# A change to a kernel

A Trainium2 kernel in raw Bass for eight cores. Each change is traced through the code before it is run; then its result is given, and at the end why.

## The inputs

From the reference program:

~~~python
kernel_name = 'mk_vit_tower_postln_d1_tok_img768_r4_0d0924'
~~~

The reference program's inputs, by name, type and shape, before any split over the cores:

~~~text
x: float32 [64, 3, 96, 96]
L0_tok_w: float32 [192, 3, 16, 16]
L0_tok_b: float32 [192]
L0_attn_ln_w: float32 [192]
L0_attn_ln_b: float32 [192]
L0_attn_mf_in_w: float32 [768, 192]
L0_attn_mf_conv_w: float32 [384, 4]
L0_attn_mf_conv_b: float32 [384]
L0_attn_mf_xproj_w: float32 [44, 384]
L0_attn_mf_dt_w: float32 [384, 12]
L0_attn_mf_dt_b: float32 [384]
L0_attn_mf_A_log: float32 [384, 16]
L0_attn_mf_D: float32 [384]
L0_attn_mf_out_w: float32 [192, 384]
L0_attn_mb_in_w: float32 [768, 192]
L0_attn_mb_conv_w: float32 [384, 4]
L0_attn_mb_conv_b: float32 [384]
L0_attn_mb_xproj_w: float32 [44, 384]
L0_attn_mb_dt_w: float32 [384, 12]
L0_attn_mb_dt_b: float32 [384]
L0_attn_mb_A_log: float32 [384, 16]
L0_attn_mb_D: float32 [384]
L0_attn_mb_out_w: float32 [192, 384]
L0_attn_proj_w: float32 [192, 384]
L0_attn_proj_b: float32 [192]
L0_ffn_phi: float32 [192, 64, 1]
L0_ffn_scale: float32 [1]
L0_ffn_w1: float32 [64, 192, 768]
L0_ffn_b1: float32 [64, 768]
L0_ffn_w2: float32 [64, 768, 192]
L0_ffn_b2: float32 [64, 192]
~~~

## The kernel

This version passes the check below. Parts that the changes do not touch are left out, as marked.

~~~python
import concourse.bass as bass
from concourse import mybir
from contextlib import ExitStack
F32, BF16 = mybir.dt.float32, mybir.dt.bfloat16
ALU = mybir.AluOpType
ACT = mybir.ActivationFunctionType
AX = mybir.AxisListType
CORES = 8
ALL_IMAGES, COLORS, SIDE, PATCH = 64, 3, 96, 16
GRID = SIDE // PATCH
M = GRID * GRID
IMAGES = ALL_IMAGES // CORES
T = IMAGES * M
PIXELS = COLORS * PATCH * PATCH
KC = PIXELS // 128
PIECE_TOKENS = (T, 252, 504, 504, 504, 252)
PIECES, PIECE = len(PIECE_TOKENS), max(PIECE_TOKENS)
PIECE_AT = [KC * sum(PIECE_TOKENS[:p]) for p in range(PIECES + 1)]
assert PIECE_AT[-1] == CORES * KC * T
REST_RING = 3
HALVES = 2
D = 192
DH = D // 2
DI = 2 * D
CH = DI // 128
W = CH * T
HALF = W // 2
C_ROWS, DECAYS, FLOWS = 3, 3, 4
NS, DR = 16, 12
BC = 2 * NS
SPLIT = 3 * BC
XD = SPLIT + DR
BLK = 2 * M
NBLK = T // BLK
EXPERTS, HID = 64, 768
HC = HID // 128
PAIRS = EXPERTS // 2
FOURS = EXPERTS // 4
W1_COLS = 3 * HID
W2_COLS = 2 * HC * D
PAIR_COLS = W1_COLS + W2_COLS
# ... lines 42 to 49 stand in the diff
BANK = 512
PACK128 = {"conv_w": 2 * CH * 4, "conv_b": 2 * CH, "dt_b": 2 * CH, "d_skip": 2 * CH, "a_log": 2 * CH * NS}
PACK96 = {"in_wT": 4 * 2 * DI, "phi": 2 * EXPERTS, "ln_w": 2, "ln_b": 2}
PACKOUT = {"out_w": 4 * DI, "proj_wT": 4 * D}
class Tally:
    def __init__(self, sem):
        self.sem, self.n = sem, 0
    def add(self, instruction):
        instruction.then_inc(self.sem, 1)
        self.n += 1
        return self.n
    def settle(self, engine, instruction):
        engine.wait_ge(self.sem, self.add(instruction))
def allocate(nc, stack, buffers, shapes, dtype=F32):
    for name, shape in shapes.items():
        buffers[name] = stack.enter_context(nc.sbuf_tensor(name, shape, dtype))[:]
def semaphores(nc, stack, names):
    return [stack.enter_context(nc.semaphore(name)) for name in names.split()]
def bank(mem, k, cols=BANK, rows=128, off=0):
    return mem.psum[0:rows, k * BANK + off:k * BANK + off + cols]
def two_banks(mem, k, cols, rows=128):
    return mem.psum[0:rows, k * BANK:(k + 2) * BANK].rearrange("p (a t) -> p a t", a=2)[:, :, 0:cols]
def parts(packed, layout):
    out, at = {}, 0
    for name, cols in layout.items():
# ... lines 75 to 77 left out
def row_stats(nc, mem, ve, rows_of, made=None, first=1):
# ... lines 79 to 81 left out
        last = nc.vector.bn_stats(mem.stats[:, i, :], rows_of(i))
    return last
def layernorm_scale(nc, mem, ve, chain, var_ready):
    for i in range(NBLK):
        last = nc.vector.bn_aggr(mem.moments[:, i, :], mem.stats[:, i, :])
    chain.settle(ve, last)
    nc.vector.tensor_scalar(mem.rstd, mem.moments[:, :, 1], 1e-5, None, ALU.add).then_inc(var_ready, 1)
def normalise(nc, mem, ve, chain, rows_in, rows_out, std_ready, count, normed):
    ve.wait_ge(std_ready, count)
    chain.settle(ve, nc.vector.reciprocal(mem.rstd, mem.rstd))
    for i in range(NBLK):
        step = nc.vector.tensor_scalar(rows_out(i), rows_in(i), mem.moments[:, i, 0:1], mem.rstd[:, i:i + 1],
                                       ALU.subtract, ALU.mult)
        if i % 2 == 1:
            step.then_inc(normed, 1)
def upper_halves(tile):
    return tile.bitcast(BF16).rearrange("p (n h) -> p n h", h=2)[:, :, 1]
def hold_clock(nc, mem, k, count):
    for _ in range(count):
        nc.tensor.transpose(bank(mem, k, 128), mem.ident, mem.ident)
def load_w1(engine, mem, w, pair, loaded):
    slot = pair % W1_SLOTS
    engine.dma_start(mem.w1_slots[slot], w["experts"][pair][:, 0:W1_COLS]).then_inc(loaded.w1[slot], 16)
# ... lines 105 to 110 stand in the diff
def patch_stage(nc, mem, w, loaded):
    with ExitStack() as stack:
        (w_loaded, row_loaded, ident_steps, prep, turned_w, kept_w, ws_made, ws_kept, rest_made, low_made, acc_made, sized, reduced, own_used, chain_sem, spread, top, quantised, var_ready, std_ready, normed, cols_made,
         cols_kept, mixed, mix_kept, squared, phi_sums, phi_root, a_exp) = semaphores(
            nc, stack, " ".join("p_" + x for x in (
# ... lines 116 to 118 left out
        x_loaded = semaphores(nc, stack, " ".join(f"p_x_loaded{p}" for p in range(PIECES)))
        tok_loaded = semaphores(nc, stack, "p_tok_loaded0 p_tok_loaded1")
# ... lines 121 to 127 left out
        def chunk_cols(p, half=None):
            step = KC // HALVES
            return slice(0, KC * tokens(p)) if half is None else slice(half * step * tokens(p), (half + 1) * step * tokens(p))
        def high(p, half=None):
            return upper_halves(mem.x[p][:, chunk_cols(p, half)])
        def rest(p, half=None):
            return mem.x_rest[p % REST_RING][:, chunk_cols(p, half)]
        def middle(p, half=None):
            return upper_halves(rest(p, half))
        def low(p, half=None):
# ... lines 138 to 140 left out
        def features(p):
            at = 2 + 2 * ((p - 1) % 3)
# ... lines 143 to 146 left out
        with nc.Block() as block:
            @block.sync
            def _(sp):
# ... lines 150 to 154 left out
                for p in range(1, PIECES):
                    cols = slice(PIECE_AT[p] - PIECE_AT[1], PIECE_AT[p + 1] - PIECE_AT[1])
# ... lines 157 to 160 left out
            def _(pool):
                step = Tally(ident_steps)
# ... lines 163 to 175 left out
            def _(act):
# ... lines 177 to 188 left out
                for p in range(1, PIECES):
# ... lines 190 to 192 left out
                    for k, (of, to) in enumerate(zip(features(p), sizes(p))):
                        step = nc.scalar.activation(to, of, ACT.Abs, bias=mem.tok_ab[:, k:k + 1], scale=mem.wq_scale[:, k:k + 1])
# ... lines 195 to 211 left out
            def _(ve):
                chain = Tally(chain_sem)
                def split(p):
                    ve.wait_ge(x_loaded[p], 16)
                    if p >= REST_RING:
                        ve.wait_ge(acc_made, p - REST_RING + 1)
                    for half in range(HALVES):
                        raw = mem.x[p][:, chunk_cols(p, half)]
                        nc.vector.tensor_tensor(rest(p, half), raw, high(p, half), ALU.subtract).then_inc(rest_made, 1)
                    for half in range(HALVES):
                        ve.wait_ge(rest_made, HALVES * p + half + 1)
                        nc.vector.tensor_tensor(low(p, half), rest(p, half), middle(p, half), ALU.subtract).then_inc(low_made, 1)
                def own_features():
                    ve.wait_ge(acc_made, 1)
                    ve.wait_ge(ws_kept, 1)
                    for k in range(2):
                        at = chain.add(nc.vector.tensor_tensor(mem.h[:, 2 * k:2 * k + 2, :], token_rows(k),
# ... lines 229 to 239 left out
                for half in range(2):
                    raw, peak, scale, inverse = mem.tok_raw[:, half], *(x[:, half:half + 1] for x in (mem.wq_max, mem.wq_scale, mem.wq_inv))
# ... lines 242 to 279 left out
            def _(pe):
# ... lines 281 to 305 left out
                def own_tokens(x, kind):
                    for kc in range(KC):
                        for i in range(NBLK):
                            last = nc.tensor.matmul(token_rows(i // 2)[:, i % 2], x[:, kc, i * BLK:(i + 1) * BLK], mem.tok_wT[:, kc, :],
                                                    start=kind == 0 and kc == 0 and i % 2 == 0, stop=kind == 2 and kc == KC - 1,
                                                    skip_group_check=True)
# ... lines 312 to 361 left out
Y_BANK, B_BANK, C_BANK, IN_BANK = (0, 6), 2, 3, 4
# ... lines 363 to 372 left out
def mixer_stage(nc, mem, w, loaded):
    with ExitStack() as stack:
# ... lines 375 to 390 left out
        def chunk(tile, c):
            return tile[:, c * T:(c + 1) * T]
# ... lines 393 to 406 left out
        def half(tile, a):
            return tile[:, a * HALF:(a + 1) * HALF]
# ... lines 409 to 419 left out
        with nc.Block() as block:
            @block.sync
            def _(sp):
                for pair in range(EARLY):
                    load_pair(sp, mem, w, pair, loaded)
                load_w1(sp, mem, w, SLOTS, loaded)
                sp.wait_ge(lazy_made, len(LAZY))
                for pair in range(EARLY, EARLY + MIDDLE):
# ... lines 428 to 433 stand in the diff
                    if kind in "uz":
                        col = (c + (CH if kind == "z" else 0)) * 128
                        for part in range(2):
                            at = (2 * d + part) * 2 * DI + col
                            last = nc.tensor.matmul(out, mem.in_wT[:, at:at + 128], mem.hT[:, part, :], start=part == 0, stop=part == 1)
                    elif kind == "xd":
                        pe.wait_ge(silu_done, (d + 1) * CH)
                        for k in range(CH):
                            at = (d * CH + k) * XD
# ... lines 443 to 457 left out
                def spread_b(u):
                    d, n = divmod(u, NS)
                    pe.wait_ge(split_ready, d + 1)
                    if u >= 1:
                        pe.wait_ge(in_made, u)
# ... lines 463 to 481 left out
                def add_y(u):
                    d, n = divmod(u, NS)
                    pe.wait_ge(z_made, u + 1)
                    for a in range(2):
                        last = nc.tensor.matmul(bank(mem, Y_BANK[d] + a, HALF), mem.ident, half(flow(u), a), start=n == 0, stop=n == NS - 1,
                                                skip_group_check=True)
                        if n == NS - 1:
                            last.then_inc(y_whole, 1)
                    if n < NS - 1:
                        last.then_inc(y_added, 1)
                def add_chunk(u):
# ... lines 493 to 495 left out
                    else:
                        pe.wait_ge(gated, 2 + c)
                    for k in range(CH):
# ... lines 499 to 503 left out
                        for a in range(2):
                            low, high = max(c * T, a * HALF), min((c + 1) * T, (a + 1) * HALF)
                            if low < high:
                                at = k * T - c * T
                                last = nc.tensor.matmul(bank(mem, Y_BANK[1] + a, high - low, 128, low - a * HALF), mem.ident,
                                                        flow(u)[:, at + low:at + high], start=False, stop=c == a + 1 and k == CH - 1, skip_group_check=True)
# ... lines 510 to 516 stand in the diff
                def out_product(d, c, i):
                    pe.wait_ge(gated, 3 + c if d == 1 else 1 if c == 0 else 2)
                    step = nc.tensor.matmul(out_psum(i), mem.gated[d][:, c * T + i * BLK:c * T + (i + 1) * BLK],
                                            mem.mix_wT[:, d, c, :], start=False,
                                            stop=d == 1 and c == CH - 1, skip_group_check=True)
# ... lines 522 to 568 left out
                for c in range(1, CH):
                    for i in range(NBLK):
                        step = out_product(1, c, i)
# ... lines 572 to 574 left out
            def _(act):
                def start_conv(d, c):
                    act.wait_ge(made, job("u", d, c) + 1)
                    nc.scalar.activation(chunk(mem.u[d], c), bank(mem, job_bank("u", d, c), T), ACT.Identity,
                                         bias=mem.conv_b[:, d * CH + c:d * CH + c + 1],
                                         scale=mem.conv_w[:, (d * CH + c) * 4 + 3:(d * CH + c) * 4 + 4]).then_inc(conv_started, 1)
                def silu_channel(d, c):
                    act.wait_ge(conv_done, d * CH + c + 1)
                    nc.scalar.activation(chunk(mem.u[d], c), chunk(mem.u[d], c), ACT.Silu).then_inc(silu_done, 1)
                def silu_gate(d, c):
                    if (d, c) == (0, 0):
                        act.wait_ge(made, job("z", 0, 0) + 1)
                        nc.scalar.activation(chunk(mem.gate[0], 0), bank(mem, job_bank("z", 0, 0), T), ACT.Silu).then_inc(act_freed, 1)
                    else:
                        act.wait_ge(lazy_made, lazy("z", d, c) + 1)
                        nc.scalar.activation(chunk(mem.gate[d], c), lazy_bank("z", d, c), ACT.Silu).then_inc(lazy_freed, 1)
                def keep_z(c):
                    act.wait_ge(lazy_made, lazy("z", 1, c) + 1)
                    act.wait_ge(less_error, 1)
                    nc.scalar.activation(chunk(mem.gate[1], c), lazy_bank("z", 1, c), ACT.Copy).then_inc(lazy_freed, 1)
                def silu_kept():
                    act.wait_ge(lazy_freed, len(LAZY))
                    nc.scalar.activation(mem.gate[1], mem.gate[1], ACT.Silu).then_inc(gate1_ready, 1)
                def keep_xd(d):
# ... lines 599 to 602 left out
                        act.wait_ge(lazy_made, lazy("xd", 1, 0) + 1)
                        xd_psum = lazy_bank("xd", 1, 0)[0:XD]
                    nc.scalar.activation(mem.xd[d][SPLIT:XD], xd_psum[SPLIT:XD], ACT.Copy).then_inc(xd_kept, 1)
                    nc.scalar.activation(mem.split[d], xd_psum[0:SPLIT], ACT.Copy).then_inc(high_kept, 1)
                    if d == 1:
# ... lines 608 to 614 stand in the diff
                    nc.scalar.activation(chunk(t_exp[0], c), bank(mem, job_bank("dt", 0, c), T), ACT.Abs,
                                         bias=mem.dt_b[:, c:c + 1]).then_inc(act_freed, 1)
                def size_and_rest(c):
                    act.wait_ge(lazy_made, lazy("dt", 1, c) + 1)
                    dt_psum, bias = lazy_bank("dt", 1, c), mem.dt_b[:, CH + c:CH + c + 1]
                    nc.scalar.activation(chunk(t_exp[1], c), dt_psum, ACT.Abs, bias=bias).then_inc(sized, 1)
                    nc.scalar.activation(chunk(mem.dt[1], c), dt_psum, ACT.Relu, bias=bias).then_inc(lazy_freed, 1)
                def exp_sizes(d):
# ... lines 623 to 626 left out
                    nc.scalar.activation(t_exp[d], t_exp[d], ACT.Exp, scale=-1.0).then_inc(exp_done, 1)
# ... lines 628 to 633 left out
                def decay(u):
# ... lines 635 to 641 left out
                    for k in range(CH):
                        c, state = (k, n) if u < WHOLE_UNITS else (u - WHOLE_UNITS, WHOLE_UNITS - NS + k)
                        at = (d * CH + c) * NS + state
# ... lines 645 to 771 left out
            def _(ve):
                chain, tap = Tally(ve_chain), Tally(tap_chain)
                def taps(d):
                    tap_at = [0] * CH
                    for c, k in ((0, 1), (0, 2), (1, 1), (0, 3), (1, 2), (2, 1), (1, 3), (2, 2), (2, 3)):
# ... lines 777 to 782 left out
                        at = (d * CH + c) * 4 + 3 - k
                        step = nc.vector.scalar_tensor_tensor(tile[:, :, now], raw[:, :, then], mem.conv_w[:, at:at + 1],
# ... lines 785 to 791 left out
                def split_rest():
                    ve.wait_ge(high_kept, 1)
                    nc.vector.tensor_tensor(mem.xd[0][0:SPLIT], bank(mem, job_bank("xd", 0, 0), T, SPLIT), mem.split[0],
                                            ALU.subtract).then_inc(ve_freed, 1)
                def rest_of_size(c):
                    ve.wait_ge(act_freed, freed(job("dt", 0, c), "a"))
                    nc.vector.tensor_scalar(chunk(mem.dt[0], c), bank(mem, job_bank("dt", 0, c), T), mem.dt_b[:, c:c + 1], 0.0,
                                            ALU.add, ALU.max).then_inc(ve_freed, 1)
                def steps():
                    ve.wait_ge(exp_done, 1)
                    nc.vector.tensor_scalar(t_one[0], t_exp[0], 1.0, None, ALU.add).then_inc(one_made, 1)
# ... lines 803 to 807 left out
                    nc.vector.tensor_tensor(mem.dt[0], mem.dt[0], t_log[0], ALU.add).then_inc(dt0_ready, 1)
                    ve.wait_ge(split_ready, 1)
                    ve.wait_ge(dt0_ready, 1)
                    nc.vector.tensor_tensor(mem.dtu[0], mem.dt[0], mem.u[0], ALU.mult).then_inc(dtu0_ready, 1)
                def state_in(u):
# ... lines 813 to 817 left out
                    ve.wait_ge(b_made, min(u, WHOLE_UNITS) + 1)
                    if u < WHOLE_UNITS:
                        source, row = chunks(mem.dtu[d]), bank(mem, B_BANK, T).unsqueeze(1).broadcast_to([128, CH, T])
                    else:
# ... lines 822 to 828 stand in the diff
                        if n == NS - 1:
# ... lines 830 to 835 stand in the diff
                                                 ALU.mult, ALU.add).then_inc(scanned, 1)
                def gate(a):
                    ve.wait_ge(y_whole, a + 1)
                    ve.wait_ge(lazy_freed, lazy("z", 0, CH - 1) + 1)
                    nc.vector.tensor_tensor(half(mem.gated[0], a), bank(mem, Y_BANK[0] + a, HALF), half(mem.gate[0], a), ALU.mult).then_inc(gated, 1)
                def gate_chunk(c):
                    ve.wait_ge(y_whole, 2 + c + 1)
                    ve.wait_ge(gate1_ready, 1)
                    if c == 1:
                        tail = HALF - T
                        y = mem.psum[:, Y_BANK[1] * BANK + T:Y_BANK[1] * BANK + T + 2 * (BANK - T)].rearrange("p (a t) -> p a t", a=2)[:, :, 0:tail]
                        gate, out = (chunk(x[1], c).rearrange("p (a t) -> p a t", a=2) for x in (mem.gate, mem.gated))
                    else:
                        y = bank(mem, Y_BANK[1] + c // 2, T, 128, 0 if c == 0 else 2 * T - HALF)
                        gate, out = chunk(mem.gate[1], c), chunk(mem.gated[1], c)
                    nc.vector.tensor_tensor(out, y, gate, ALU.mult).then_inc(gated, 1)
# ... lines 852 to 867 left out
                for k in range(1, CH):
                    tile = chunk(flow(UNITS - 1), k)
                    nc.vector.tensor_tensor(tile, tile, chunk(mem.last_c, k), ALU.mult).then_inc(last_z_made, 1)
# ... lines 871 to 875 left out
C_TURNED_BANK = 7
def lay_wide(nc, mem, pairs):
    wide = bank(mem, 2, NBLK * 2 * EXPERTS).rearrange("p (a e i n) -> p e n a i", a=NBLK, e=2, i=2)
    for e in range(2):
        last = nc.vector.tensor_copy(mem.xs[:, pairs, 2 * e, e * IMAGES:(e + 1) * IMAGES].rearrange("p n (a i) -> p n a i", i=2), wide[:, e, pairs])
    return last
def lay_narrow(nc, mem, pairs):
    narrow = bank(mem, 3, NBLK * EXPERTS).rearrange("p (a i n) -> p n a i", a=NBLK, i=2)
    for e in range(2):
        half = slice(e * 64, (e + 1) * 64)
# ... lines 886 to 912 stand in the diff
                step.settle(pool, nc.gpsimd.memset(mem.mask[:, 0:1], 0.0))
                step.settle(pool, nc.gpsimd.memset(mem.mask[0:M, 0:1], 1.0))
                step.settle(pool, nc.gpsimd.tensor_scalar(mem.mask[:, 1:2], mem.mask[:, 0:1], -1.0, 1.0, ALU.mult, ALU.add))
                step.settle(pool, nc.gpsimd.memset(mem.owner4, 0.0))
# ... lines 917 to 922 left out
            def _(ve):
                chain = Tally(chain_sem)
                layernorm_scale(nc, mem, ve, chain, var_ready)
                ve.wait_ge(std_ready, 1)
                chain.settle(ve, nc.vector.scalar_tensor_tensor(mem.norm, mem.rstd, 1e-12, mem.norm, ALU.mult, ALU.max))
                chain.settle(ve, nc.vector.reciprocal(mem.norm, mem.norm))
                for i in range(NBLK):
                    nc.vector.tensor_scalar(mem.xn[:, i, :], sums(mem, i), mem.moments[:, i, 0:1], mem.norm[:, i:i + 1],
                                            ALU.subtract, ALU.mult).then_inc(xn_ready, 1)
# ... lines 932 to 935 left out
                last.then_inc(normed, 1)
                lT = lT_psum.rearrange("p (b t) -> p b t", t=M)
                eT = mem.eT.rearrange("p (b t) -> p b t", t=M)
                over_tokens = mem.tok_stat.unsqueeze(2).broadcast_to([EXPERTS, IMAGES, M])
                over_slots = mem.slot_stat.unsqueeze(2).broadcast_to([BLK, NBLK, EXPERTS])
                ve.wait_ge(l_made, 1)
# ... lines 942 to 964 stand in the diff
                nc.scalar.activation(mem.norm, mem.moments[:, :, 1], ACT.Sqrt, scale=float(D))
                nc.scalar.activation(mem.rstd, mem.rstd, ACT.Sqrt).then_inc(std_ready, 1)
                for half in range(2):
                    act.wait_ge(xn_turned, half + 1)
# ... lines 969 to 979 stand in the diff
                for half in range(2):
                    for i in range(NBLK):
                        pe.wait_ge(xn_ready, i + 1)
                        last = nc.tensor.transpose(turn_psum[half][:, i * BLK:(i + 1) * BLK], mem.xn[:, i, half * DH:(half + 1) * DH],
# ... lines 984 to 994 left out
                last.then_inc(lc_made, 1)
                pe.wait_ge(normed, 1)
                for i in range(NBLK):
                    nc.tensor.matmul(sums(mem, i), mem.ident[0:BLK, 0:BLK], mem.h2[:, i, :], start=i % 2 == 0, stop=False, skip_group_check=True)
                hold_clock(nc, mem, 3, 6)
                pe.wait_ge(d_ready, 1)
# ... lines 1001 to 1007 stand in the diff
                    nc.tensor.matmul(bank(mem, 2, 2 * EXPERTS, 128, i * 2 * EXPERTS), mem.xn[:, i, 0:128], both, start=True, stop=True)
                    for e in range(2):
                        last = nc.tensor.matmul(bank(mem, 3, EXPERTS, 128, i * EXPERTS)[e * 64:(e + 1) * 64], mem.xn[:, i, 128:D],
                                                both[:, e * EXPERTS:(e + 1) * EXPERTS], start=True, stop=True)
# ... lines 1012 to 1034 stand in the diff
                    load_w2(sp, mem, w, pair, loaded)
                    if pair + ahead < PAIRS:
                        first_weights(pair + ahead)
                sp.wait_ge(down_made, (PAIRS - 1 - SLOTS) // 2 + 1)
                cut = 2 * (HC - LAST_CHUNKS) * D
                for cols, arrived in ((slice(0, cut), loaded.w2), (slice(cut, W2_COLS), loaded.rest)):
                    for pair in (PAIRS - 2, PAIRS - 1):
                        sp.dma_start(mem.w2_slots[pair % SLOTS][:, cols], w["experts"][pair][:, W1_COLS:][:, cols]).then_inc(arrived[pair % SLOTS], 16)
                sp.wait_ge(normed, 2)
                sp.dma_start(out[0:2].rearrange("a p m -> p a m"), mem.h2[:, 0:2, :]).then_inc(sent, 16)
                sp.wait_ge(sent, 32)
            @block.tensor
# ... lines 1047 to 1071 stand in the diff
                        pick = mem.ident[0:EXPERTS, 4 * g + e:4 * g + e + 1].broadcast_to([EXPERTS, 32])
                        last = nc.tensor.matmul(bank(mem, SHARE_BANK, T)[32 * e:32 * (e + 1)], pick, mem.cT, start=True, stop=True)
                    last.then_inc(share_made, 1)
                def turn(g):
                    pe.wait_ge(copied, g + 1)
                    if g >= 1:
                        pe.wait_ge(biased, 4 * g)
# ... lines 1079 to 1088 stand in the diff
                        down_chunks(g, range(HC)).then_inc(down_made, 1)
                    else:
                        down_chunks(g, range(HC - LAST_CHUNKS))
                def down_rest():
                    g = FOURS - 1
                    for pair in (2 * g, 2 * g + 1):
                        pe.wait_ge(loaded.rest[pair % SLOTS], 16)
                    down_chunks(g, range(HC - LAST_CHUNKS, HC)).then_inc(down_made, 1)
                def down_chunks(g, chunks):
                    for c in chunks:
                        for e in range(4):
                            at = (2 * c + e % 2) * D
# ... lines 1101 to 1103 left out
                def join(g):
                    pe.wait_ge(ys_kept, g + 1)
                    pe.wait_ge(share_kept, g + 1)
                    for i in range(NBLK):
                        last = nc.tensor.matmul(sums(mem, i), mem.share[:, i * BLK:(i + 1) * BLK], mem.ys, start=False,
                                                stop=g == FOURS - 1, skip_group_check=True)
                        if i % 2 == 1:
                            last.then_inc(summed, 1)
                def bias():
# ... lines 1113 to 1119 stand in the diff
                    if g == 1:
                        bias()
                    if g >= 1:
                        down(g - 1)
                        join(g - 1)
# ... lines 1125 to 1142 left out
            def _(act):
                def gelu(g):
                    act.wait_ge(biased, 4 * g + 4)
                    if g >= 1:
                        act.wait_ge(down_made, g)
                    nc.scalar.activation(mem.hidden, mem.biased, ACT.Gelu).then_inc(hidden_ready, 1)
                def keep_ys(g):
                    act.wait_ge(down_made, g + 1)
# ... lines 1151 to 1158 stand in the diff
                    if g + 1 < FOURS:
                        gelu(g + 1)
                act.wait_ge(var_ready, 1)
                nc.scalar.activation(mem.rstd, mem.rstd, ACT.Sqrt).then_inc(std_ready, 1)
                act.wait_ge(shift_ready, 1)
                for i in range(2, NBLK):
                    nc.scalar.activation(mem.h2[:, i, :], sums(mem, i), ACT.Identity, bias=mem.norm[:, i:i + 1],
                                         scale=mem.rstd[:, i:i + 1]).then_inc(last_normed, 1)
                act.wait_ge(last_normed, NBLK - 2)
                nc.scalar.dma_start(out[2:NBLK].rearrange("a p m -> p a m"), mem.h2[:, 2:NBLK, :]).then_inc(sent, 16)
            @block.vector
# ... lines 1170 to 1176 stand in the diff
                def add_bias(g):
                    ve.wait_ge(turned, g + 1)
                    if g >= 1:
                        ve.wait_ge(hidden_ready, g)
                    for hh in range(2):
                        for a in range(2):
# ... lines 1183 to 1185 left out
                            nc.vector.tensor_tensor(dst.rearrange("p t (e b) -> p t e b", e=2), src.rearrange("p t (e b) -> p t e b", e=2),
                                                    b1.unsqueeze(3).broadcast_to([128, 3, 2, IMAGES]), ALU.add).then_inc(biased, 1)
                def keep_share(g):
                    ve.wait_ge(share_made, g + 1)
                    if g >= 1:
# ... lines 1191 to 1197 stand in the diff
                    add_bias(g)
                    if g == FOURS - 2:
                        copy_up(FOURS - 1)
                    keep_share(g)
                chain.settle(ve, row_stats(nc, mem, ve, lambda i: sums(mem, i), summed, 2 * FOURS - 1))
                layernorm_scale(nc, mem, ve, chain, var_ready)
                ve.wait_ge(std_ready, 1)
                chain.settle(ve, nc.vector.reciprocal(mem.rstd, mem.rstd))
                nc.vector.scalar_tensor_tensor(mem.norm, mem.moments[:, :, 0], -1.0, mem.rstd, ALU.mult, ALU.mult).then_inc(shift_ready, 1)
                for i in range(2):
                    nc.vector.tensor_scalar(mem.h2[:, i, :], sums(mem, i), mem.moments[:, i, 0:1], mem.rstd[:, i:i + 1],
                                            ALU.subtract, ALU.mult).then_inc(normed, 1)
def build(nc, w, out):
    buffers = {}
    with ExitStack() as stack:
        buffers["psum"] = stack.enter_context(nc.psum_tensor("psum", [128, 8 * BANK], F32))[:]
# ... lines 1214 to 1226 left out
        slots = [early[:, s * PAIR_COLS:(s + 1) * PAIR_COLS] for s in range(EARLY)]
        with ExitStack() as prelude:
            allocate(nc, prelude, buffers, {"pack96": [DH, sum(PACK96.values())], "dt_wT": [XD, 2 * DI], "hT": [DH, 2, T]})
            buffers |= parts(buffers["pack96"], PACK96)
# ... lines 1231 to 1238 stand in the diff
        buffers |= parts(buffers["pack128"], PACK128)
        buffers["xproj_wT"] = buffers["dtu1"][:, 0:2 * CH * XD]
        with ExitStack() as before:
            allocate(nc, before, buffers, {
                "tok_raw": [128, 2, PIXELS], "packout": [DH, sum(PACKOUT.values())], "ones": [128, 128], "tok_ab": [128, 2],
                "wq_max": [128, 2], "wq_scale": [128, 2], "wq_inv": [128, 2], "f_max": [128, 2, PIECES - 1], "f_size0": [128, 3 * PIECE // 2],
                "f_size1": [128, 3 * PIECE // 2], "one_max": [128, 1], "own_peak": [BLK, 1], "top_max": [1, 1], "q_scale": [BLK, 1], "q_inv": [BLK, 1],
                "ws_row": [BLK, D], "b_row": [BLK, D], "h": [BLK, NBLK, D], "hn": [BLK, NBLK, D], "proj_bias": [BLK, D],
                "phi_sq": [DH, 2 * EXPERTS], "phi_n2": [DH, EXPERTS], "phi_scale": [DH, 1]})
# ... lines 1248 to 1261 stand in the diff
        last = slots[SLOTS - 1][:, W1_COLS:]
        cut = NBLK * D
        buffers["xn"] = last[0:BLK, 0:cut].rearrange("p (i d) -> p i d", i=NBLK)
        buffers["xnT"] = last[0:DH, cut:cut + 2 * T].rearrange("p (h t) -> p h t", h=2)
# ... lines 1266 to 1277 left out
        at = 0
        for name, cols in (("up_out", HID // 2), ("biased", HC * 32), ("hidden", HC * 32)):
            buffers[name] = buffers["rows"][:, at:at + cols]
            at += cols
        assert at <= NBLK * D
        mem = type("Memory", (), buffers)
        loaded = type("Loaded", (), {part: semaphores(nc, stack, " ".join(f"loaded_{part}_{s}" for s in range(W1_SLOTS)))
# ... lines 1285 to 1292 stand in the diff
    from concourse.bass_utils import run_bass_kernel_spmd as run
    a = {name.removeprefix("L0_"): np.asarray(value) for name, value in inputs.items()}
    ways = ("attn_mf_", "attn_mb_")
    def by_rows(v, p):
        return v.reshape(-1, p, v.shape[-1]).transpose(1, 0, 2).reshape(p, -1)
    def both(name, p, turn=False):
# ... lines 1299 to 1306 left out
        assert [pieces[n].shape[1] for n in layout] == list(layout.values())
# ... lines 1308 to 1319 left out
    w1 = a["ffn_w1"].reshape(PAIRS, 2, D, HID)
    w1 = np.stack([w1[:, 0, 0:128], w1[:, :, 128:].reshape(PAIRS, 128, HID), w1[:, 1, 0:128]], axis=2).reshape(PAIRS, 128, W1_COLS)
    w2 = a["ffn_w2"].reshape(PAIRS, 2, HC, 128, D).transpose(0, 3, 2, 1, 4).reshape(PAIRS, 128, 2 * HC * D)
# ... lines 1323 to 1340 left out
~~~

## The check

Each version is built for the chip and then run in the instruction-level simulator with its race detector on. The run must end, and the outputs must be finite and agree with the reference within bounds. A version can fail by a data race, a semaphore race, a deadlock, NaN or inf, wrong values, a read of memory that it has not written, or a refusal by the build. The simulator fills memory that was never written with NaN and refuses most reads of bytes that still belong to an earlier tile. The race detector takes semaphore waits and drains, with what follows from them, as order. Queue order serves between TensorE's matmuls and transposes, except in the row-tile case below; on another engine it does not order a compute instruction's write after an earlier compute instruction's read, whatever the distance. It also counts as data races, when nothing orders them, two engines on one PSUM bank and 32-partition quadrant, reads included; two matmuls from different row tiles of one tiling mode into one bank and quadrant; and two Pool instructions in which different Q7 cores both read or both write the same 16 partitions, the cores being counted from each operand's start partition. A wait on an engine's compute instruction covers its earlier compute instructions. Most reads of SBUF or PSUM bytes last written under another tensor's name are refused, padding included.

## Change 1, to the kernel above

~~~diff
--- before.py
+++ after.py
@@ -42,8 +42,10 @@
 EARLY, MIDDLE, LATE = 7, 1, 3
 SLOTS = EARLY + MIDDLE + LATE
 W1_SLOTS = SLOTS + 1
+FIRST_PART = W2_COLS // 2
 HOLD_FIRST, HOLD_SECOND, HOLD_LAST = {4: 20, 3: 20}, {4: 20, 3: 20}, (20, 6, 4)
 LAST_CHUNKS = 2
+HOLD_LAID = 3
 X_COLS = CORES * KC * T
 QMAX = 127.0
 ROUND = 12582912.0
@@ -105,6 +107,9 @@
 def load_w2(engine, mem, w, pair, loaded):
     slot = pair % SLOTS
     engine.dma_start(mem.w2_slots[slot], w["experts"][pair][:, W1_COLS:]).then_inc(loaded.w2[slot], 16)
+def load_w2_part(engine, mem, w, pair, cols, loaded):
+    slot = pair % SLOTS
+    engine.dma_start(mem.w2_slots[slot][:, cols], w["experts"][pair][:, W1_COLS:][:, cols]).then_inc(loaded.w2[slot], 16)
 def load_pair(engine, mem, w, pair, loaded):
     load_w1(engine, mem, w, pair, loaded)
     load_w2(engine, mem, w, pair, loaded)
@@ -428,6 +433,8 @@
                     load_pair(sp, mem, w, pair, loaded)
                 sp.wait_ge(gated, 2)
                 load_w1(sp, mem, w, EARLY + MIDDLE, loaded)
+                sp.wait_ge(y_added, NS + 6)
+                load_w2_part(sp, mem, w, EARLY + MIDDLE, slice(0, FIRST_PART), loaded)
             @block.tensor
             def _(pe):
                 def product(out, kind, d, c):
@@ -510,7 +517,7 @@
                     last.then_inc(y_whole, 1)
                 def add_skip(d, a):
                     pe.wait_ge(skip_ready, d * CH + CH - 1 + a)
-                    nc.tensor.matmul(bank(mem, Y_BANK[d] + a, HALF), mem.ident, half(mem.gated[d], a), start=False, stop=False, skip_group_check=True)
+                    nc.tensor.matmul(bank(mem, Y_BANK[d] + a, HALF), mem.ident, half(mem.u[d], a), start=False, stop=False, skip_group_check=True)
                 def residual(i):
                     pe.wait_ge(gated, 1)
                     nc.tensor.matmul(out_psum(i), mem.ident[0:BLK, 0:BLK], mem.h2[:, i, :], start=i % 2 == 0, stop=False, skip_group_check=True)
@@ -608,7 +615,7 @@
                         nc.scalar.activation(mem.xd[1][0:SPLIT], xd_psum[0:SPLIT], ACT.Copy).then_inc(lazy_freed, 1)
                 def skip(d, c):
                     act.wait_ge((dtu0_ready, dtu1_ready)[d], 1)
-                    nc.scalar.activation(chunk(mem.gated[d], c), chunk(mem.u[d], c), ACT.Copy,
+                    nc.scalar.activation(chunk(mem.u[d], c), chunk(mem.u[d], c), ACT.Copy,
                                          scale=mem.d_skip[:, d * CH + c:d * CH + c + 1]).then_inc(skip_ready, 1)
                 def size(c):
                     act.wait_ge(made, job("dt", 0, c) + 1)
@@ -822,7 +829,6 @@
                         source, row = chunk(mem.dtu[1], u - WHOLE_UNITS).unsqueeze(1).broadcast_to([128, CH, T]), chunks(last_rows())
                     nc.vector.tensor_tensor(chunks(in_psum()), source, row, ALU.mult).then_inc(in_made, 1)
                 def scan(u):
-                    ve.wait_ge(in_made, u + 1)
                     ve.wait_ge(decayed, u + 1)
                     if u >= FLOWS:
                         d, n = divmod(flow_before(u), NS)
@@ -830,6 +836,7 @@
                             ve.wait_ge(y_whole, 2)
                         else:
                             ve.wait_ge(y_added, flow_before(u) + 1 - d)
+                    ve.wait_ge(in_made, u + 1)
                     order = slice(None, None, 1) if u < NS else slice(W - 1, None, -1)
                     tile = flow(u)
                     nc.vector.tensor_tensor_scan(tile[:, order], mem.decay[u % DECAYS][:, order], in_psum()[:, order], 0.0,
@@ -886,27 +893,45 @@
         last = nc.scalar.activation(mem.xs[half, pairs, 1, e * IMAGES:(e + 1) * IMAGES].rearrange("p n (a i) -> p n a i", i=2),
                                     narrow[half, pairs], ACT.Copy)
     return last
-def route_stage(nc, mem, w, loaded):
+UP_BANK = 6
+def up_products(nc, mem, pe, g, loaded, begun):
+    for pair in (2 * g, 2 * g + 1):
+        pe.wait_ge(loaded.w1[pair % W1_SLOTS], 16 * (pair // W1_SLOTS + 1))
+    for a in range(2):
+        pair = 2 * g + a
+        for k in range(3):
+            for hh in range(2):
+                row = 32 * (2 * a + hh)
+                at = k * HID + hh * HID // 2
+                last = nc.tensor.matmul(bank(mem, UP_BANK + g % 2, HID // 2)[row:row + 2 * IMAGES], mem.xs[:, pair, k, :],
+                                        mem.w1_slots[pair % W1_SLOTS][:, at:at + HID // 2], start=k == 0, stop=k == 2)
+        last.then_inc(begun.up_made, 1)
+def freed_first_weights(nc, mem, sp, w, pair, loaded, begun):
+    sp.wait_ge(begun.up_made, pair - W1_SLOTS + 1)
+    load_w1(sp, mem, w, pair, loaded)
+def route_stage(nc, mem, w, loaded, begun):
     with ExitStack() as stack:
         (chain_sem, var_ready, std_ready, normed, xn_ready, xn_turned, xn_kept, l_made, lc_made,
-         tok_shift, tok_exp, slot_shift, slot_exp, d_ready, d_turned, d_masked, mask_made, c_ready, xs_made) = semaphores(
+         tok_shift, tok_exp, slot_shift, slot_exp, d_ready, d_turned, d_masked, mask_made, c_ready, c_turned, xs_made) = semaphores(
             nc, stack, " ".join("r_" + x for x in (
                 "chain var std normed xn_ready xn_turned xn_kept l_made lc_made tok_shift tok_exp slot_shift "
-                "slot_exp d_ready d_turned d_masked mask_made c_ready xs_made").split()))
+                "slot_exp d_ready d_turned d_masked mask_made c_ready c_turned xs_made").split()))
         turn_psum = [bank(mem, 2 + half, T, DH) for half in range(2)]
         lT_psum = bank(mem, 4, T, EXPERTS)
         lc_psum = bank(mem, 5, NBLK * EXPERTS, BLK).rearrange("p (a n) -> p a n", a=NBLK)
         d_psum = bank(mem, 6, NBLK * EXPERTS, BLK).rearrange("p (a n) -> p a n", a=NBLK)
+        d_split = d_psum.rearrange("p a (n e) -> p a e n", e=2)
         c_psum = bank(mem, C_TURNED_BANK, T, EXPERTS)
         with nc.Block() as block:
             @block.sync
             def _(sp):
-                load_w2(sp, mem, w, EARLY + MIDDLE, loaded)
+                load_w2_part(sp, mem, w, EARLY + MIDDLE, slice(FIRST_PART, W2_COLS), loaded)
                 for pair in range(EARLY + MIDDLE + 1, SLOTS - 1):
                     load_pair(sp, mem, w, pair, loaded)
                 load_w1(sp, mem, w, SLOTS - 1, loaded)
                 sp.wait_ge(xs_made, 1)
                 load_w2(sp, mem, w, SLOTS - 1, loaded)
+                freed_first_weights(nc, mem, sp, w, W1_SLOTS, loaded, begun)
             @block.gpsimd
             def _(pool):
                 step = Tally(mask_made)
@@ -942,23 +967,23 @@
                 chain.settle(ve, nc.vector.tensor_reduce(mem.tok_stat, lT, AX.X, ALU.max))
                 nc.vector.tensor_tensor(eT, lT, over_tokens, ALU.subtract).then_inc(tok_shift, 1)
                 ve.wait_ge(lc_made, 1)
-                chain.settle(ve, nc.vector.tensor_reduce(mem.slot_stat, lc_psum, AX.X, ALU.max))
-                nc.vector.tensor_tensor(lc_psum, lc_psum, over_slots, ALU.subtract).then_inc(slot_shift, 1)
+                peaks = chain.add(nc.vector.tensor_reduce(mem.slot_stat, lc_psum, AX.X, ALU.max))
                 ve.wait_ge(tok_exp, 1)
                 chain.settle(ve, nc.vector.tensor_reduce(mem.tok_stat, eT, AX.X, ALU.add))
                 chain.settle(ve, nc.vector.reciprocal(mem.tok_stat, mem.tok_stat))
                 nc.vector.tensor_tensor(eT, eT, over_tokens, ALU.mult).then_inc(d_ready, 1)
+                ve.wait_ge(chain.sem, peaks)
+                nc.vector.tensor_tensor(lc_psum, lc_psum, over_slots, ALU.subtract).then_inc(slot_shift, 1)
+                ve.wait_ge(d_turned, 1)
+                ve.wait_ge(mask_made, 8)
+                nc.vector.tensor_scalar(mem.d_pair[:, :, :, 0, :], d_split, mem.mask[:, 0:1], None, ALU.mult).then_inc(d_masked, 1)
                 ve.wait_ge(slot_exp, 1)
                 chain.settle(ve, nc.vector.tensor_reduce(mem.slot_stat, lc_psum, AX.X, ALU.add))
                 chain.settle(ve, nc.vector.reciprocal(mem.slot_stat, mem.slot_stat))
-                ve.wait_ge(d_turned, 1)
-                ve.wait_ge(mask_made, 8)
-                for i in range(2):
-                    nc.vector.tensor_scalar(mem.d_pair[:, :, :, i, :], d_psum.rearrange("p a (n e) -> p a e n", e=2), mem.mask[:, i:i + 1],
-                                            None, ALU.mult).then_inc(d_masked, 1)
                 nc.vector.tensor_tensor(mem.c_soft, lc_psum, over_slots, ALU.mult).then_inc(c_ready, 1)
                 ve.wait_ge(xs_made, 1)
-                lay_wide(nc, mem, slice(0, 2))
+                lay_wide(nc, mem, slice(0, 2)).then_inc(begun.wide_laid, 1)
+                lay_wide(nc, mem, slice(2, PAIRS)).then_inc(begun.wide_laid, 1)
             @block.scalar
             def _(act):
                 act.wait_ge(var_ready, 1)
@@ -969,11 +994,18 @@
                     nc.scalar.activation(mem.xnT[:, half, :], turn_psum[half], ACT.Copy).then_inc(xn_kept, 1)
                 act.wait_ge(tok_shift, 1)
                 nc.scalar.activation(mem.eT, mem.eT, ACT.Exp).then_inc(tok_exp, 1)
+                act.wait_ge(d_turned, 1)
+                act.wait_ge(mask_made, 8)
+                nc.scalar.activation(mem.d_pair[:, :, :, 1, :], d_split, ACT.Copy, scale=mem.mask[:, 1:2]).then_inc(d_masked, 1)
                 act.wait_ge(slot_shift, 1)
                 nc.scalar.activation(lc_psum, lc_psum, ACT.Exp).then_inc(slot_exp, 1)
                 act.wait_ge(xs_made, 1)
                 act.wait_ge(mask_made, 8)
-                lay_narrow(nc, mem, slice(0, 2))
+                lay_narrow(nc, mem, slice(0, 2)).then_inc(begun.narrow_laid, 1)
+                lay_narrow(nc, mem, slice(2, PAIRS)).then_inc(begun.narrow_laid, 1)
+                act.wait_ge(c_turned, 1)
+                nc.scalar.activation(mem.cT, c_psum, ACT.Copy).then_inc(begun.c_kept, 1)
+                act.preload_act_table(ACT.Gelu)
             @block.tensor
             def _(pe):
                 hold_clock(nc, mem, 3, 24)
@@ -1001,7 +1033,7 @@
                 for i in range(NBLK):
                     last = nc.tensor.transpose(d_psum[:, i], mem.eT[:, i * BLK:(i + 1) * BLK], mem.ident[0:EXPERTS, 0:EXPERTS])
                 last.then_inc(d_turned, 1)
-                hold_clock(nc, mem, 3, 5)
+                hold_clock(nc, mem, 3, 4)
                 pe.wait_ge(d_masked, 2)
                 for i in range(NBLK):
                     both = mem.d_pair[:, i].rearrange("p e i n -> p (e i n)")
@@ -1012,23 +1044,27 @@
                 last.then_inc(xs_made, 1)
                 pe.wait_ge(c_ready, 1)
                 for i in range(NBLK):
-                    nc.tensor.transpose(c_psum[:, i * BLK:(i + 1) * BLK], mem.c_soft[:, i, :], mem.ident[0:BLK, 0:BLK])
-UP_BANK, TURN_BANK, DOWN_BANK, SHARE_BANK = 6, 4, 5, 2
-def expert_stage(nc, mem, w, out, loaded):
+                    last = nc.tensor.transpose(c_psum[:, i * BLK:(i + 1) * BLK], mem.c_soft[:, i, :], mem.ident[0:BLK, 0:BLK])
+                last.then_inc(c_turned, 1)
+                hold_clock(nc, mem, 4, HOLD_LAID)
+                pe.wait_ge(begun.wide_laid, 1)
+                pe.wait_ge(begun.narrow_laid, 1)
+                up_products(nc, mem, pe, 0, loaded, begun)
+TURN_BANK, DOWN_BANK, SHARE_BANK = 4, 5, 2
+def expert_stage(nc, mem, w, out, loaded, begun):
     with ExitStack() as stack:
-        (up_made, copied, turned, biased, hidden_ready, down_made, ys_kept, share_made, share_kept, summed, chain_sem,
-         var_ready, std_ready, shift_ready, normed, last_normed, sent, wide_laid, narrow_laid, c_kept) = semaphores(
+        (copied, turned, biased, hidden_ready, down_made, ys_kept, share_made, share_kept, summed, chain_sem,
+         var_ready, std_ready, shift_ready, normed, last_normed, sent) = semaphores(
             nc, stack, " ".join("e_" + x for x in (
-                "up_made copied turned biased hidden down_made ys_kept share_made share_kept summed chain var std shift normed last_normed sent wide_laid narrow_laid c_kept").split()))
+                "copied turned biased hidden down_made ys_kept share_made share_kept summed chain var std shift normed last_normed sent").split()))
         HALF_HID = HID // 2
         with nc.Block() as block:
             @block.sync
             def _(sp):
                 def first_weights(pair):
-                    sp.wait_ge(up_made, pair - W1_SLOTS + 1)
-                    load_w1(sp, mem, w, pair, loaded)
+                    freed_first_weights(nc, mem, sp, w, pair, loaded, begun)
                 ahead = W1_SLOTS - SLOTS + 4
-                for pair in range(W1_SLOTS, SLOTS + ahead):
+                for pair in range(W1_SLOTS + 1, SLOTS + ahead):
                     first_weights(pair)
                 for pair in range(SLOTS, PAIRS - 2):
                     sp.wait_ge(down_made, (pair - SLOTS) // 2 + 1)
@@ -1047,25 +1083,15 @@
             def _(pe):
                 def up(g):
                     if g == 1:
-                        pe.wait_ge(wide_laid, 1)
-                        pe.wait_ge(narrow_laid, 1)
-                    for pair in (2 * g, 2 * g + 1):
-                        pe.wait_ge(loaded.w1[pair % W1_SLOTS], 16 * (pair // W1_SLOTS + 1))
+                        pe.wait_ge(begun.wide_laid, 2)
+                        pe.wait_ge(begun.narrow_laid, 2)
                     if g >= 2:
                         pe.wait_ge(copied, g - 1)
-                    for a in range(2):
-                        pair = 2 * g + a
-                        for k in range(3):
-                            for hh in range(2):
-                                row = 32 * (2 * a + hh)
-                                at = k * HID + hh * HALF_HID
-                                last = nc.tensor.matmul(bank(mem, UP_BANK + g % 2, HALF_HID)[row:row + 2 * IMAGES], mem.xs[:, pair, k, :],
-                                                        mem.w1_slots[pair % W1_SLOTS][:, at:at + HALF_HID], start=k == 0, stop=k == 2)
-                        last.then_inc(up_made, 1)
+                    up_products(nc, mem, pe, g, loaded, begun)
                 def share(g):
                     if g == 0:
-                        pe.wait_ge(c_kept, 1)
-                        pe.wait_ge(wide_laid, 1)
+                        pe.wait_ge(begun.c_kept, 1)
+                        pe.wait_ge(begun.wide_laid, 2)
                     else:
                         pe.wait_ge(share_kept, g)
                     for e in range(4):
@@ -1079,10 +1105,12 @@
                     for t in range(3):
                         last = nc.tensor.transpose(bank(mem, TURN_BANK, 128, 128, t * 128), mem.up_out[:, t * 128:(t + 1) * 128], mem.ident)
                     last.then_inc(turned, 1)
+                def w2_loads(pair):
+                    return pair // SLOTS + (2 if pair % SLOTS == EARLY + MIDDLE else 1)
                 def down(g):
                     pe.wait_ge(hidden_ready, g + 1)
                     for pair in (2 * g, 2 * g + 1):
-                        pe.wait_ge(loaded.w2[pair % SLOTS], 16 * (pair // SLOTS + 1))
+                        pe.wait_ge(loaded.w2[pair % SLOTS], 16 * w2_loads(pair))
                     if g >= 1:
                         pe.wait_ge(ys_kept, g)
                     if g < FOURS - 1:
@@ -1113,7 +1141,8 @@
                     for i in range(NBLK):
                         nc.tensor.matmul(sums(mem, i), mem.cT[:, i * BLK:(i + 1) * BLK], mem.b2, start=False, stop=False, skip_group_check=True)
                 for g in range(FOURS - 2):
-                    up(g)
+                    if g >= 1:
+                        up(g)
                     share(g)
                     turn(g)
                     hold_clock(nc, mem, 3, HOLD_FIRST.get(FOURS - g, 0))
@@ -1151,8 +1180,6 @@
                     if g >= 1:
                         act.wait_ge(summed, 2 * g)
                     nc.scalar.activation(mem.ys, bank(mem, DOWN_BANK, D), ACT.Copy).then_inc(ys_kept, 1)
-                lay_narrow(nc, mem, slice(2, PAIRS)).then_inc(narrow_laid, 1)
-                nc.scalar.activation(mem.cT, bank(mem, C_TURNED_BANK, T, EXPERTS), ACT.Copy).then_inc(c_kept, 1)
                 gelu(0)
                 for g in range(FOURS):
                     keep_ys(g)
@@ -1170,7 +1197,7 @@
             def _(ve):
                 chain = Tally(chain_sem)
                 def copy_up(g):
-                    ve.wait_ge(up_made, 2 * (g + 1))
+                    ve.wait_ge(begun.up_made, 2 * (g + 1))
                     if g >= 1:
                         ve.wait_ge(turned, g)
                     nc.vector.tensor_copy(mem.up_out, bank(mem, UP_BANK + g % 2, HALF_HID)).then_inc(copied, 1)
@@ -1191,7 +1218,6 @@
                         ve.wait_ge(summed, 2 * g)
                     nc.vector.tensor_tensor(mem.share.rearrange("p (b t) -> p b t", t=M), bank(mem, SHARE_BANK, T).rearrange("p (b t) -> p b t", t=M),
                                             mem.owner.unsqueeze(2).broadcast_to([128, IMAGES, M]), ALU.mult).then_inc(share_kept, 1)
-                lay_wide(nc, mem, slice(2, PAIRS)).then_inc(wide_laid, 1)
                 for g in range(FOURS):
                     if g < FOURS - 1:
                         copy_up(g)
@@ -1231,8 +1257,8 @@
         allocate(nc, stack, buffers, {"middle_slot": [128, MIDDLE * PAIR_COLS], "w1_slot": [128, W1_COLS]})
         slots += [buffers["middle_slot"]]
         mixer = stack.enter_context(ExitStack())
-        allocate(nc, mixer, buffers, {"dt0": [128, W], "dtu0": [128, W], "gate0": [128, W]})
-        assert 3 * W >= W1_COLS
+        allocate(nc, mixer, buffers, {"dt0": [128, W], "dtu0": [128, W], "u0": [128, W], "u1": [128, W]})
+        assert 3 * W >= W1_COLS and 4 * W >= W1_COLS + FIRST_PART
         allocate(nc, mixer, buffers, {
             "pack128": [128, sum(PACK128.values())], "a_neg": [128, 2 * CH * NS], "mix_wT": [128, 2, CH, D], "dtu1": [128, W]})
         allocate(nc, mixer, buffers, {"pick": [SPLIT, BC]}, BF16)
@@ -1248,14 +1274,14 @@
             allocate(nc, before, buffers, {"tok_wT": [128, KC, D]}, BF16)
             buffers |= parts(buffers["packout"], PACKOUT)
         with ExitStack() as during:
-            names = ("u0", "u1", "decay0", "decay1", "flow0", "flow1", "flow2", "flow3", "dt1", "gate1", "decay2")
+            names = ("gate0", "decay0", "decay1", "flow0", "flow1", "flow2", "flow3", "dt1", "gate1", "decay2")
             allocate(nc, during, buffers, {**{x: [128, W] for x in names}, **{f"c_row{i}": [128, T] for i in range(C_ROWS)}, "xd1": [XD, T]})
             buffers["xd"] = [buffers["dtu0"][0:XD, 0:T], buffers["xd1"]]
             allocate(nc, during, buffers, {"split0": [SPLIT, T], "split1": [SPLIT, T]}, BF16)
         for x, n in (("u", 2), ("decay", DECAYS), ("flow", FLOWS), ("dt", 2), ("dtu", 2), ("gate", 2), ("f_size", 2), ("c_row", C_ROWS), ("split", 2)):
             buffers[x] = [buffers[f"{x}{i}"] for i in range(n)]
         buffers["last_c"] = buffers["flow3"]
-        buffers["gated"] = buffers["u"]
+        buffers["gated"] = buffers["gate"]
         mixer.close()
         late = stack.enter_context(nc.sbuf_tensor("late_slots", [128, LATE * PAIR_COLS], F32))[:]
         slots += [late[:, s * PAIR_COLS:(s + 1) * PAIR_COLS] for s in range(LATE)]
@@ -1285,8 +1311,10 @@
                                      for part in ("w1", "w2", "rest")})
         patch_stage(nc, mem, w, loaded)
         mixer_stage(nc, mem, w, loaded)
-        route_stage(nc, mem, w, loaded)
-        expert_stage(nc, mem, w, out, loaded)
+        names = ("wide_laid", "narrow_laid", "c_kept", "up_made")
+        begun = type("Begun", (), dict(zip(names, semaphores(nc, stack, " ".join(names)))))
+        route_stage(nc, mem, w, loaded, begun)
+        expert_stage(nc, mem, w, out, loaded, begun)
 def kernel(**inputs):
     import numpy as np
     import concourse.bacc as bacc
~~~

### Trace

1. The diff, hunk by hunk.
 - Constants: FIRST_PART = W2_COLS // 2 = 1152 and HOLD_LAID = 3.
 - load_w2_part: a column slice of a w2 slot, 16 on loaded.w2[slot].
 - Mixer sync: waits y_added >= 22, then loads w2 columns 0:1152 of pair 8.
 - add_skip and skip: now use mem.u[d] instead of mem.gated[d].
 - scan: the in_made wait moves below the flow waits.
 - up_products and freed_first_weights become shared helpers; begun holds wide_laid, narrow_laid, c_kept, up_made.
 - Route sync: second w2 part of pair 8, and the w1 load of pair 12.
 - Route vector: softmax order changed, one d_pair half, all of lay_wide.
 - Route scalar: the other d_pair half, all of lay_narrow, cT from bank 7, a Gelu table preload.
 - Route tensor: hold 5 becomes 4, c_turned, a hold in bank 4, up_products(0) into bank 6.
 - Expert: those parts removed, w2_loads counts.
 - build: u0/u1 move to the mixer region, gate0 to "during", gated = gate.

2. Space. W = 864, so each W buffer takes 3456 bytes. The mixer region gains one (dt0, dtu0, gate0 becomes dt0, dtu0, u0, u1); "during" loses one (11 becomes 10). "During" goes from 43776 to 40320 bytes and "before" is about 33.5 KB, so the peak does not grow. The assertion reads 4 * 864 = 3456 >= 2304 + 1152 = 3456, exactly equal, and holds.

3. Does the early load of slot 8 hit live bytes? w1 covers floats 0:2304 (dt0, dtu0, u0 columns 0:576); the first w2 part covers 2304:3456 (rest of u0, all of u1). u0 is last read by add_skip(0, a). gate(1) waits y_whole >= 2, so gated >= 2 follows direction 0's PE sums if add_skip(0) is issued before them. y_added gets 15 from direction 0 (n = 0..14), then one per unit, so 22 means add_y(22). For u1 the last reader is add_skip(1, a), which itself waits for the skip writes and, through them, dtu1_ready. Its place in the PE program is in left-out lines, so nothing is concluded against it.

4. Does gated = gate break a value? gate(a) writes half(gate[0], a) from the same half, the same elements in one instruction, and gate_chunk does likewise. The waits on lazy_freed and gate1_ready already ordered ACT's Silu writes before DVE's access. out_product reads after gated. The skip product stays in u until add_skip. Closed.

5. Scan: both waits still stand before tensor_tensor_scan, and in_made comes from an earlier instruction of the same queue. No cycle appears.

6. Counts on loaded.w2[8]. Pair 8: two DMAs, 32, and w2_loads(8) = 0 + 2, wait 32. Pair 19: 1 + 2 = 3, wait 48. Pair 30: 2 + 2 = 4, wait 64, with the cut part adding the fourth 16. Both first DMAs may be in flight together, but 32 needs all of both. Pair 19's load waits down_made >= 5, after the group 4 wait. No ambiguity.

7. up_products(0) in route. It writes bank 6 rows 0, 32, 64, 96 (16 each), after wide_laid >= 1 and narrow_laid >= 1. The former readers of bank 6 are the two d_pair steps, closed by `pe.wait_ge(d_masked, 2)`. Pair 12's w1 load goes to slot 0 after up_made >= 1, which the last pair 0 matmul raises; PE waited loaded.w1[0] >= 16 before it. The hold in bank 4 overwrites lT_psum, whose DVE reads precede c_ready, already awaited. Bank 7: up(1) writes it in the expert stage after share(0) waited c_kept. All ordered.

8. Second lay calls: DVE reads bank 2, ACT reads bank 3, and PE is in banks 7, 4 and 6. The wide_laid values 1 and 2 come from DVE alone, narrow_laid from ACT alone. The cT copy waits c_turned before reading bank 7. SHARE_BANK = 2 is written after wide_laid >= 2. Clean.

9. Softmax reorder on DVE. `peaks = chain.add(...)` is awaited before lc_psum is shifted; tok_stat steps settle each time. ACT's Exp on bank 5 waits slot_shift, and DVE's sum of bank 5 waits slot_exp. No cycle: ACT needs d_turned before reaching slot_exp; PE needs d_ready for that; DVE raises d_ready without slot_exp.

10. The split masking. DVE runs `ve.wait_ge(d_turned, 1)`, `ve.wait_ge(mask_made, 8)`, then `tensor_scalar(mem.d_pair[:, :, :, 0, :], d_split, ...)`. ACT runs `act.wait_ge(d_turned, 1)`, `act.wait_ge(mask_made, 8)`, then `activation(mem.d_pair[:, :, :, 1, :], d_split, ACT.Copy, scale=mem.mask[:, 1:2])`. The operands are legal: three free dims, and a per-partition scale on Copy is already used in skip. The outputs are different bytes of d_pair (index 0 against 1). The input is one: d_split is a view of d_psum, bank 6, BLK = 72 partitions, quadrants 0, 1 and 2, all 256 columns for each engine.

11. Does anything order these two reads? DVE before its read: slot_shift is raised, and tok_exp has been awaited. ACT's Exp on eT raised tok_exp before ACT's masking, so tok_exp says nothing about the masking. ACT after its read: it waits slot_shift, raised before DVE's read, so this does not cover DVE's masking either. slot_exp, raised after ACT's masking, is awaited by DVE only after DVE's masking. d_masked is awaited by PE alone. The common predecessors d_turned and mask_made release both. So neither read precedes the other by any semaphore.

12. Do two reads matter? The Trainium skill's page on PSUM (Partial Sum Buffer) states that ScalarE and VectorE reading the same bank and quadrant at once raises a collision, reads against reads included, and the readers can get wrong data. The check counts that as a data race. The removed lines had both masks on DVE in a loop, so only one engine read bank 6.

13. Weighing. The pair in steps 10 and 11 is unordered on every schedule and lies on the straight path of the route stage. The hidden place of add_skip(1) is only an open point. Waits can all be met, so no hang is foreseen, and the detector should report bank 6, ACT read against DVE read, first: a data race is forecast.

Verdict before the run: it fails with a data race (chance of passing: 4 in 100).

### Result

The version failed with a data race.

~~~text
PsumBankConflict: PSUM bank conflict (core 0): DVE READ(psum) and the earlier Activation READ(psum) both use PSUM bank 6, partitions 0-31, and nothing orders them: the earlier instruction is Activation instruction #202 and engine DVE is only synchronized with Activation instructions through #201.
Prior Instruction I-2087 : ACT Activation wait:S[r_mask_made]>=8 out=[dt.float32@rows_set+288:[[768, 72], [64, 8], [1, 32]]] in=[dt.float32@psum_set+3072:[[4096, 72], [64, 4], [1, 2], [2, 32]], 0, dt.float32@mask_set+1:[[2, 72], [1, 1]], 0] func=ActivationFunctionType.Copy  update:S[r_d_masked]++1
Current Instruction I-2062 : DVE TensorScalarPtr wait:S[r_mask_made]>=8 out=[dt.float32@rows_set+256:[[768, 72], [64, 8], [1, 32]]] in=[dt.float32@psum_set+3072:[[4096, 72], [64, 4], [1, 2], [2, 32]], dt.float32@mask_set:[[2, 72], [1, 1]]] op0=AluOpType.mult reverse0=False op1=AluOpType.bypass reverse1=False apply_transpose=False is_tensor_scalar_addr=False is_scalar_tensor_tensor=False is_tensor_tensor_scan=False negate_second_output=False  update:S[r_d_masked]++1
~~~

## Trying a fix

Steps 10 and 11 found this fault: in bank 6, Activation instruction #202 is the read for `d_pair` index 1, the DVE read is for index 0, and DVE knows Activation only through #201. A repair can add one edge between these two reads; waiting in ACT for DVE's `d_masked` increment keeps the split.

~~~diff
--- before.py
+++ after.py
@@ -996,4 +996,5 @@
                 nc.scalar.activation(mem.eT, mem.eT, ACT.Exp).then_inc(tok_exp, 1)
                 act.wait_ge(d_turned, 1)
+                act.wait_ge(d_masked, 1)
                 act.wait_ge(mask_made, 8)
                 nc.scalar.activation(mem.d_pair[:, :, :, 1, :], d_split, ACT.Copy, scale=mem.mask[:, 1:2]).then_inc(d_masked, 1)
~~~

Only DVE can supply the first `d_masked` count, because ACT's own increment follows its wait, so DVE's read of bank 6 ends before ACT's begins. DVE raises it without needing `slot_exp`, so no cycle arises, and PE still waits for 2. The open risks are the early load over `u1`, with `add_skip(1)` called in left-out lines, and the place of `cT`, now written in the route stage; neither shows a printed fault. Chance of passing: 85 in 100.

The patched version passed the check.

The pass confirms that `act.wait_ge(d_masked, 1)` orders the two reads; the patched version was not run on a chip. It cures the fault and keeps the split between engines, but gives up the overlap of the two maskings, and ACT's Exp on bank 5 now follows DVE's masking as well. Moving DVE's masking below `ve.wait_ge(slot_exp, 1)` would also order the reads. `add_skip(1)` and `cT` passed only as part of the whole.

## Why change 1 failed

Disjoint outputs in `d_pair` do not help: the check's rule counts two engines' reads on one bank and quadrant. Before the change, both masks ran in one loop on DVE. On a chip the fault would show when the two reads overlap: the Trainium skill's PSUM page measured ScalarE-read with VectorE-read raising PSUM_COLLISION, with mostly wrong data. This kernel was not run on a chip.

The trace in hindsight. The forecast was right. Step 11 decided it by finding no semaphore between the two masking reads. Step 10 supplied the shared bank, and step 12 the rule that reads count. The recounts agree: 1152 columns, 3456 on both sides of the assertion, 40320 bytes, waits of 32, 48 and 64, and 72 partitions in quadrants 0 to 2. Step 3 rested on the left-out order of `add_skip`, and step 5 on the left-out order of `state_in` and `scan`. The patched version keeps the early load, the u/gate swap and the moved `in_made` wait unchanged, so the simulator accepts both open points there.

To carry over. When work on one PSUM tile is split between VectorE and ScalarE, check the bank and quadrant of the input as well as the output bytes: two reads released by the same semaphore still need an order between them, or different banks or quadrants.
